# A change to a kernel

A Trainium2 kernel in Tile. Each change is traced through the code before it is run; then its result is given, and at the end why.

## The inputs

From the reference program:

~~~python
kernel_name = 'mk_rec_standalone_d1_rec_5a0562'
def setup_inputs(seed: int = 0):
    np.random.seed(seed)
    _w = jnp.asarray
    def _rec_inputs():
        import jax
        import jax.numpy as jnp
        _rk = jax.random.key(seed)
        r_x = -0.000520686 + 1.00062 * jax.random.normal(jax.random.fold_in(_rk, 1), (1024, 64, 16), jnp.float32)
        return r_x
    r_x = _rec_inputs()
    def _L0_rec_setup():
        import jax, jax.numpy as jnp
        import numpy as np
        B, F, E = (2048, 64, 16)
        CROSS = [128, 128, 128]
        def _cin_forward(x, Ws, bs, fc_w, fc_b, split_half=True):
            x0 = x
            h = x
            xs = []
            n = len(Ws)
            for i in range(n):
                z = jnp.einsum('bfe,bge->bfge', x0, h)
                Bn, f0, fh, e = z.shape
                z = z.reshape(Bn, f0 * fh, e)
                y = jnp.einsum('oc,bce->boe', Ws[i], z) + bs[i][None, :, None]
                if split_half and i != n - 1:
                    half = y.shape[1] // 2
                    x_i, h = (y[:, :half, :], y[:, half:, :])
                else:
                    x_i, h = (y, y)
                xs.append(x_i)
            pooled = jnp.sum(jnp.concatenate(xs, axis=1), axis=2)
            return pooled @ fc_w.T + fc_b
        key = jax.random.key(seed)
        ks = jax.random.split(key, 16)
        x = jax.random.normal(ks[0], (B, F, E), dtype=jnp.float32)
        prev = F
        ws, bs = ([], [])
        fc_in = 0
        for i, out_ch in enumerate(CROSS):
            in_ch = F * prev
            s = 1.0 / np.sqrt(in_ch)
            ws.append(jax.random.uniform(ks[1 + 2 * i], (out_ch, in_ch), jnp.float32, -s, s))
            bs.append(jax.random.uniform(ks[2 + 2 * i], (out_ch,), jnp.float32, -s, s))
            if i != len(CROSS) - 1:
                out_ch //= 2
            prev = out_ch
            fc_in += prev
        sfc = 1.0 / np.sqrt(fc_in)
        fc_w = jax.random.uniform(ks[10], (1, fc_in), jnp.float32, -sfc, sfc)
        fc_b = jax.random.uniform(ks[11], (1,), jnp.float32, -sfc, sfc)
        return {'x': x, 'W0': ws[0], 'b0': bs[0], 'W1': ws[1], 'b1': bs[1], 'W2': ws[2], 'b2': bs[2], 'fc_w': fc_w, 'fc_b': fc_b}
    _L0_rec_all = _L0_rec_setup()
    _L0_rec_in = {k: v for k, v in _L0_rec_all.items() if k in ('W0', 'b0', 'W1', 'b1', 'W2', 'b2', 'fc_w', 'fc_b', )}
    del _L0_rec_all
    return {
        "r_x": r_x,
        "L0_rec_W0": _L0_rec_in["W0"],
        "L0_rec_b0": _L0_rec_in["b0"],
        "L0_rec_W1": _L0_rec_in["W1"],
        "L0_rec_b1": _L0_rec_in["b1"],
        "L0_rec_W2": _L0_rec_in["W2"],
        "L0_rec_b2": _L0_rec_in["b2"],
        "L0_rec_fc_w": _L0_rec_in["fc_w"],
        "L0_rec_fc_b": _L0_rec_in["fc_b"],
    }
~~~

## The kernel

This version passes the check below.

~~~python
from contextlib import ExitStack
import concourse.bass as bass
import concourse.tile as tile
from concourse import mybir
from concourse._compat import with_exitstack
F32 = mybir.dt.float32
AF = mybir.ActivationFunctionType
ALU = mybir.AluOpType
AX = mybir.AxisListType
F = 64
E = 16
B = 1024
CB = 32
N = CB * E
H2 = N // 2
NCH = B // CB
NI = 4
NJ = 4
NT = NI * NJ
XR = 128 + NI
EXT = 96
HEAD = [2, 3, 0, 1]
NF = len(HEAD)
KEPT = HEAD[-2:]
NV = 200
FIRST = 4
SQ = slice(96, 128)
@with_exitstack
def cin_kernel(ctx, tc, xra, xrb, wh, w0r, w1h, w2t, wx1, wx0, vec, out):
    nc = tc.nc
    ctx.enter_context(tc.manual_schedule())
    const = ctx.enter_context(tc.tile_pool(name="const", bufs=1))
    setup = ctx.enter_context(tc.tile_pool(name="setup", bufs=1))
    xp = ctx.enter_context(tc.tile_pool(name="xp", bufs=3))
    zp = ctx.enter_context(tc.tile_pool(name="zp", bufs=12))
    sp = ctx.enter_context(tc.tile_pool(name="sp", bufs=2))
    ps = ctx.enter_context(tc.tile_pool(name="ps", bufs=2, space=bass.MemoryType.PSUM))
    dr = ctx.enter_context(tc.tile_pool(name="dr", bufs=1, space=bass.MemoryType.DRAM))
    halves = [slice(0, F), slice(F, 128)]
    def const_tile(name, shape):
        return const.tile(shape, F32, tag=name, name=name)
    def z_tile(name):
        return zp.tile([128, NI, N], F32, tag="z", name=name)
    def flat_tile(name):
        return z_tile(name).rearrange("p i n -> p (i n)")
    def set_tile(name):
        return setup.tile([128, NI * N], F32, tag="set", name=name)
    vs = const_tile("vs", [128, NV])
    nc.scalar.dma_start(out=vs, in_=vec)
    fc2, bh1, bh2 = vs[:, 0:1], vs[:, 1:2], vs[0:64, 2:3]
    bcol, fcol, fcb = vs[:, 3:5], vs[:, 5:7], vs[:, 7:8]
    w0ds, fcr = vs[:, 8:72], vs[:, 72:200]
    fv2 = const_tile("fv2", [128, 32])
    nc.scalar.copy(fv2, fc2.to_broadcast([128, 32]))
    v0w = const_tile("v0w", [128, 2, F])
    v1w = const_tile("v1w", [128, 2, F])
    misc = ps.tile([128, N], F32, tag="acc", name="misc", bufs=4)
    zeros = nc.const_aps.tensor(0.0, [128, 128])
    for n in (128,) * 6 + (64,):
        nc.tensor.matmul(misc[:, 0:n], zeros, zeros[:, 0:n], start=True, stop=True)
    shift = const_tile("shift", [128, 96])
    nc.gpsimd.memset(shift, 0.0)
    for base in (0, 64, -64):
        nc.gpsimd.affine_select(
            out=shift, in_=shift, compare_op=ALU.not_equal, fill=1.0, base=base,
            pattern=[[-1, 96]], channel_multiplier=1,
        )
    ones = const_tile("ones", [128, 2])
    nc.gpsimd.memset(ones, 0.0)
    nc.gpsimd.memset(ones[0:64, 0:1], 1.0)
    nc.gpsimd.memset(ones[64:128, 1:2], 1.0)
    w_all = const_tile("w_all", [128, NT, 192])
    w_sq = const_tile("w_sq", [128, 192])
    res = const_tile("res", [128, 128])
    xas, xbs, xxs, xrs, sqs = {}, {}, {}, {}, {}
    def load_xa(c, at=slice(0, NI)):
        if c not in xas or at.start == 0:
            xas[c] = xp.tile([128, NI, N], F32, tag="xa", name=f"xa_{c}")
        nc.sync.dma_start(
            out=xas[c][:, at, :],
            in_=bass.AP(
                tensor=xra.tensor, offset=c * XR * N + at.start * N,
                ap=[[N, 128], [1, (at.stop - at.start) * N]],
            ),
        )
    def load_xb(c, first=NJ):
        xb = xp.tile([128, NJ, N], F32, tag="xb", name=f"xb_{c}")
        for at in (slice(0, first), slice(first, NJ)):
            if at.start < NJ:
                nc.sync.dma_start(out=xb[:, at, :], in_=xrb[c, :, at, :])
        xbs[c] = [xb[:, j, :] for j in range(NJ)]
    def load_shared(first):
        xr = xrs[first] = sp.tile([128, 2, N], F32, tag="xr", name=f"xr_{first}")
        for k in (first // 2, first // 2 + 1):
            xxs[k] = sp.tile([128, N], F32, tag="xx", name=f"xx_{k}", bufs=4)
        for n in range(4):
            c = first + n
            nc.sync.dma_start(
                out=xr[32 * n : 32 * n + 32],
                in_=bass.AP(
                    tensor=xra.tensor, offset=c * XR * N, ap=[[N, 32], [32 * N, 2], [1, N]]
                ),
            )
            nc.sync.dma_start(out=xxs[c // 2][halves[c % 2]], in_=xra[c, 0:F])
        sqs[first] = sp.tile([128, N], F32, tag="sq", name=f"sq_{first}")
        nc.scalar.activation(sqs[first], xr[:, 0, :], AF.Square)
    def load_chunk(c):
        load_xa(c)
        load_xb(c)
    c0, c1, c2, c3 = HEAD
    w0t = z_tile("w0t")
    w2s = [flat_tile(f"w2_{k}") for k in range(2)]
    w1s = set_tile("w1s")
    load_xa(c0, slice(0, 1))
    load_xa(c0, slice(1, 4))
    nc.sync.dma_start(out=w0t[:, 0, :], in_=wh)
    load_xa(c1, slice(0, 1))
    nc.sync.dma_start(out=w0t[:, 1:NJ, :], in_=w0r)
    load_xa(c1, slice(1, 4))
    w0s = [w0t[:, j, :].rearrange("p (i v g) -> p i v g", v=2, g=F) for j in range(NJ)]
    xb_gps = xp.tile([128, NJ, N], F32, tag="xb", name="xb_gps")
    for k in range(2):
        nc.sync.dma_start(out=w2s[k], in_=w2t[k])
    nc.sync.dma_start(out=w1s, in_=w1h)
    load_xa(c2)
    load_xb(c2, 1)
    def shifted(c, j, tag):
        xbs.setdefault(c, {})[j] = ps.tile(
            [128, N], F32, tag=tag, name=f"xp_{c}_{j}", bufs=4 if tag == "acc" else 2
        )
    def shift_pair(c, js):
        for r, j in enumerate(js):
            for h in range(2):
                at = 4 * (j + 1) + 16 * h
                nc.tensor.matmul(
                    xbs[c][j][halves[h]], shift[halves[r], at : at + F],
                    xas[c][halves[r], 0, :], start=True, stop=True,
                )
    for j, tag in enumerate(("y", "y", "set", "acc")):
        shifted(c0, j, tag)
    shift_pair(c0, (0, 1))
    shift_pair(c0, (2, 3))
    acc = const_tile("acc", [128, 2, NCH // 2, CB])
    hb = const_tile("hb", [128, NF // 2, N])
    accs, uus, zs, ys, parts = {}, {}, {}, {}, {}
    def new_acc(c, n=N, tag="acc"):
        if c == NCH - 1:
            parts[c] = [
                (ps.tile([128, H2], F32, tag=tag, name=f"acc_{c}_{n}", bufs=bufs), cols)
                for n, (tag, bufs, cols) in enumerate(
                    (("acc", 4, slice(0, H2)), ("set", 2, slice(H2, N)))
                )
            ]
            return
        accs[c] = ps.tile([128, n], F32, tag=tag, name=f"acc_{c}", bufs=4 if tag == "acc" else 2)
    def product(c, j, first=0, last=NI, engine=nc.vector):
        if first == 0:
            zs[c, j] = z_tile(f"z_{c}_{j}")
        at = slice(first, last)
        engine.tensor_tensor(
            zs[c, j][:, at, :], xas[c][:, at, :],
            xbs[c][j].unsqueeze(1).to_broadcast([128, last - first, N]), ALU.mult,
        )
        if j == NJ - 1:
            nc.scalar.activation(zs[c, j][SQ, 0, :], xas[c][SQ, 0, :], AF.Square)
    def w_cols(c):
        return slice(64, 192) if c % 2 else slice(0, 128)
    def tiles(j):
        return (1, 2, 3, 0) if j == NJ - 1 else range(NI)
    def pieces(c):
        return parts[c] if c in parts else [(accs[c], slice(0, N))]
    def contract(c, j, piece=0):
        acc_c, cols = pieces(c)[piece]
        for i in tiles(j):
            t = j * NI + i
            nc.tensor.matmul(
                acc_c, w_all[:, t, w_cols(c)], zs[c, j][:, i, cols],
                start=(t == 0 and c % 4 < 2), stop=(t == NT - NI and c % 4 >= 2),
            )
    def contract_shared(first):
        chunks = range(first, first + 4)
        ends = chunks if first == 0 else chunks[:2]
        for k in (first // 2, first // 2 + 1):
            ys[k] = ps.tile([128, N], F32, tag="y", name=f"y_{k}")
        groups = {c: slice(32 * (c % 4), 32 * (c % 4) + 32) for c in chunks}
        for m in range(2):
            for c, at in groups.items():
                n, xr = c % 2, xrs[first][groups[c], m]
                for acc_c, cols in pieces(c):
                    nc.tensor.matmul(
                        acc_c[halves[1 - n]], v1w[at, m], xr[:, cols],
                        start=(m == 0 and c not in ends), stop=False,
                        tile_position=(at.start, 64 * (1 - n)),
                    )
                nc.tensor.matmul(
                    ys[c // 2][halves[n]], v0w[at, m], xr, start=(m == 0), stop=(m == 1),
                    tile_position=(at.start, 64 * n),
                )
        for c, at in groups.items():
            for acc_c, cols in pieces(c):
                for n in range(2):
                    h = n == c % 2
                    nc.tensor.matmul(
                        acc_c[halves[n]], w_sq[at, w_cols(c)][:, 64 * n : 64 * n + 64],
                        sqs[first][at, cols], start=h and (first == 0 or c not in ends),
                        stop=(c in ends), tile_position=(at.start, 64 * n),
                    )
    def half_contract(c, *js, last=None):
        for j in js:
            for i in tiles(j):
                t = j * NI + i
                for n in range(2):
                    nc.tensor.matmul(
                        accs[c][halves[n]], w_all[:, t, 0:64],
                        zs[c, j][:, i, n * H2 : (n + 1) * H2],
                        start=(t == 0), stop=(j == last and i == tiles(j)[-1]),
                    )
    def keep_h1(c):
        for n in range(2):
            nc.scalar.activation(
                hb[halves[c % 2], c // 2, n * H2 : (n + 1) * H2], accs[c][halves[n]],
                AF.Identity, bias=bh1[halves[n]],
            )
    def head_q(k, j):
        for i in tiles(j):
            t = j * NI + i
            for c in (2 * k, 2 * k + 1):
                nc.tensor.matmul(
                    accs[c][halves[1 - c % 2]], w_all[:, t, 64:128], zs[c, j][:, i, :],
                    start=(t == 0), stop=False,
                )
    def uu_tile(k):
        if k not in uus:
            uus[k] = sp.tile([128, 2, N], F32, tag="uu", name=f"uu_{k}")
        return uus[k]
    def factors(c, which=slice(0, 1)):
        uu = uu_tile(c // 2)[halves[c % 2], 0, :]
        h = halves[c % 2]
        for acc_c, cols in pieces(c)[which]:
            q = sp.tile([128, N], F32, tag="q", name=f"q_{c}_{cols.start}")
            nc.scalar.copy(q[h, cols], acc_c[64 - h.start : 128 - h.start])
            if c in HEAD:
                hc = hb[h, c // 2, :]
                nc.vector.tensor_tensor(hc, acc_c[h], hc, ALU.add)
                nc.vector.tensor_tensor(uu, hc, q[h], ALU.mult)
                continue
            nc.vector.scalar_tensor_tensor(
                uu[:, cols], acc_c[h], bh1[h], q[h, cols], ALU.add, ALU.mult
            )
    def x_v0x(k):
        nc.vector.scalar_tensor_tensor(uu_tile(k)[:, 1, :], ys[k], cx, xxs[k], ALU.add, ALU.mult)
    def sums(k, rows=slice(0, 128), of=slice(0, 2), half=slice(0, CB)):
        nc.vector.tensor_reduce(
            acc[rows, of, k, half],
            uus[k][rows, of, E * half.start : E * half.stop].rearrange("p k (b e) -> p k b e", e=E),
            AX.X,
            ALU.add,
        )
    def h1_weights(j, other=None):
        nc.vector.tensor_tensor(
            w_all[:, j * NI : (j + 1) * NI, 0:64], w0s[j][:, :, 0, :],
            w0s[j][:, :, 1, :] if other is None else other, ALU.add,
        )
    new_acc(c0, H2)
    nc.scalar.copy(xb_gps[:, 0, :], xbs[c0][1])
    xbs[c0][1] = xb_gps[:, 0, :]
    for i in (0, 2):
        product(c0, 1, i, i + 2, engine=nc.gpsimd)
    w0p = ps.tile([128, 2, NI, F], F32, tag="set", name="w0p")
    w0q = misc.rearrange("p (j i g) -> p j i g", i=NI, g=F)
    w0o = [w0p[:, 0], w0p[:, 1], w0q[:, 0], w0q[:, 1]]
    product(c0, 0, 0, 1)
    product(c0, 0, 1, 2)
    nc.scalar.copy(w0o[0], w0s[0][:, :, 1, :])
    h1_weights(0, w0o[0])
    product(c0, 0, 2, NI)
    nc.scalar.copy(w0o[1], w0s[1][:, :, 1, :])
    product(c0, 2, 0, 2)
    h1_weights(1, w0o[1])
    product(c0, 2, 2, NI)
    for j in (2, 3):
        nc.scalar.copy(w0o[j], w0s[j][:, :, 1, :])
    nc.vector.memset(w0o[3][SQ, 0, :], 0.0)
    for j in (2, 3):
        h1_weights(j, w0o[j])
    half_contract(c0, 0)
    for j, tag in ((0, "y"), (3, "acc"), (1, "y"), (2, "set")):
        shifted(c1, j, tag)
    shift_pair(c1, (0, 3))
    half_contract(c0, 1)
    shift_pair(c1, (1, 2))
    new_acc(c1, H2)
    nc.scalar.copy(xb_gps[:, 1, :], xbs[c1][3])
    xbs[c1][3] = xb_gps[:, 1, :]
    product(c0, 3)
    load_chunk(c3)
    half_contract(c0, 2, 3, last=3)
    keep_h1(c0)
    for j in range(NJ - 1):
        product(c1, j)
    product(c1, NJ - 1, engine=nc.gpsimd)
    v2r = flat_tile("v2r")[:, 0:1024].rearrange("p (n c) -> p n c", n=2)
    v2t = res[:, 0:F]
    for n in range(2):
        pv = ps.tile([128, 512], F32, tag=("set", "y")[n], name=f"pv2_{n}")
        for k in range(4):
            nc.tensor.matmul(
                pv[32 * k : 32 * k + 32], fv2, w2s[n][:, k * 512 : (k + 1) * 512],
                start=True, stop=True,
                tile_position=(0, 32 * k),
            )
        nc.vector.transpose(v2r[:, n, :], pv)
    v2q = v2r.rearrange("p n (s r) -> p (n s) r", r=32)[:, :, 0]
    for h in range(2):
        at = slice(32 * h, 32 * h + 32)
        nc.vector.tensor_copy(v2t[halves[h], at], v2q[halves[h]])
        nc.scalar.copy(v2t[halves[1 - h], at], v2q[halves[h]])
    half_contract(c1, 0, 3, 1)
    m_sb = z_tile("m_sb")
    pms = [
        ps.tile([128, N], F32, tag=tag, name=f"pm_{m}", bufs=4 if tag == "acc" else 2)
        for m, tag in enumerate(("acc", "set", "y", "y"))
    ]
    for m in (0, 1):
        for n in range(2):
            for h in range(2):
                nc.tensor.matmul(
                    pms[m + 2 * n][halves[h ^ n]], v2t[halves[h]],
                    w1s[halves[h], (m + 2 * n) * N : (m + 2 * n + 1) * N], start=True, stop=True,
                )
    cx = const_tile("cx", [128, 1])
    pcx = ps.tile([128, 1], F32, tag="acc", name="pcx", bufs=4)
    for to in halves:
        nc.tensor.matmul(pcx[to], v2t[0:64], bh2, start=True, stop=True)
    xb2 = ps.tile([128, N], F32, tag="set", name=f"xp_{c2}_{NJ - 1}")
    nc.scalar.copy(xb2, xbs[c2][NJ - 1])
    xbs[c2][NJ - 1] = xb2
    for m in (0, 2, 1, 3):
        nc.scalar.copy(m_sb[:, m, :], pms[m])
    half_contract(c1, 2, last=2)
    md = dr.tile([EXT, EXT, F], F32, tag="md", name="md")
    row = EXT * F
    def m_ap(f1, f2, dims):
        return bass.AP(tensor=md.tensor, offset=md.offset + f1 * row + f2 * F, ap=dims)
    m_rows = m_sb.rearrange("p m c -> p (m c)")
    for half, queue in enumerate((nc.sync, nc.scalar)):
        queue.dma_start(
            out=m_ap(0, 32 * half, [[row, F], [1, 32 * F]]), in_=m_rows[halves[half]]
        )
    nc.sync.dma_start(out=m_ap(64, 32, [[row, 32], [1, 32 * F]]), in_=m_rows[64:96])
    nc.sync.dma_start(out=m_ap(32, 64, [[row, 32], [1, 32 * F]]), in_=m_rows[32:64])
    nc.sync.dma_start(out=m_ap(64, 64, [[row, 32], [1, 4 * F]]), in_=m_rows[0:32, 0 : 4 * F])
    nc.sync.dma_start(
        out=m_ap(64, 68, [[row, 4], [4 * F, 7], [1, 4 * F]]),
        in_=m_rows[0:4, 4 * F :].rearrange("p (k c) -> p k c", c=4 * F),
    )
    for j in (0, 1):
        xb3 = ps.tile([128, N], F32, tag="y", name=f"xp_{c3}_{j}")
        nc.scalar.copy(xb3, xbs[c3][j])
        xbs[c3][j] = xb3
    nc.scalar.copy(cx, pcx)
    keep_h1(c1)
    new_acc(c2, H2)
    for j in range(NJ):
        product(c2, j)
    product(c3, NJ - 1, engine=nc.gpsimd)
    half_contract(c2, *range(NJ), last=3)
    ms = set_tile("ms").rearrange("p (v t g) -> p v t g", v=2, g=F)
    def skewed(f1, f2, dims):
        at = len(dims) - 2
        return m_ap(f1, f2, dims[:at] + [[row + F, F]] + dims[at:])
    queues = (nc.sync, nc.scalar)
    def read_columns(j, queue, half):
        queue.dma_start(
            out=ms[halves[half], 1, j * NI : (j + 1) * NI],
            in_=skewed(0, 16 * half + 4 * (j + 1), [[row, NI], [1, F]]),
        )
    def read_rows(js, queue, half):
        queue.dma_start(
            out=ms[halves[half], 0].rearrange("p (j i) g -> p j (i g)", i=NI)[:, js],
            in_=skewed(
                16 * half + 4 * (js.start + 1), 0, [[4 * row, js.stop - js.start], [1, NI * F]]
            ),
        )
    for half, queue in enumerate(queues):
        read_rows(slice(0, 1), queue, half)
        read_columns(0, queue, half)
        read_rows(slice(1, NJ), queue, half)
    new_acc(c3, H2)
    for j in range(NJ - 1):
        product(c3, j)
    keep_h1(c2)
    half_contract(c3, 0, 3, 1, 2, last=2)
    for j in range(1, NJ):
        for half in range(2):
            read_columns(j, nc.scalar if half and j == 2 else nc.sync, half)
    dg = res[:, F:128]
    nc.sync.dma_start(out=dg[SQ], in_=m_ap(32, 32, [[row + F, 32], [1, F]]))
    nc.sync.dma_start(out=w_sq[:, 64:128], in_=m_ap(0, 0, [[0, 4], [row + F, 32], [1, F]]))
    def q_weights(j):
        at = slice(j * NI, (j + 1) * NI)
        nc.vector.tensor_tensor(w_all[:, at, 64:128], ms[:, 0, at], ms[:, 1, at], ALU.add)
    keep_h1(c3)
    for j in range(NJ):
        q_weights(j)
    nc.vector.tensor_copy(w_all[SQ, (NJ - 1) * NI, 64:128], dg[SQ])
    nc.scalar.copy(w_all[:, :, 128:192], w_all[:, :, 0:64])
    for to in (slice(0, 64), slice(128, 192)):
        nc.scalar.copy(w_sq[:, to], w0ds)
    for c in KEPT:
        new_acc(c, tag="set")
    for j in range(NJ):
        head_q(0, j)
    cst = const_tile("cst", [128, 1])
    made = set()
    def load_products(c, other=None):
        for n in (c,) if other is None else (c, other):
            if n not in made:
                load_chunk(n)
                if n % 4 == 1:
                    load_shared(n - 1)
                made.add(n)
        for j in range(NJ):
            product(c, j)
    def weigh(w, fc, out):
        nk, n = out.shape[-1], fc.shape[-1]
        w = w.rearrange("p (k c) -> p k c", c=n)
        nc.vector.tensor_tensor(w, w, fc.unsqueeze(1).to_broadcast([128, nk, n]), ALU.mult)
        nc.vector.tensor_reduce(out, w, AX.X, ALU.add)
    def to_groups(w, part):
        for at in range(0, 128, 32):
            for n in range(2):
                for m in range(2):
                    q = 64 * n + 32 * m
                    nc.scalar.copy(
                        w[at : at + 32, m, 32 * n : 32 * n + 32], part[q : q + 32]
                    )
    load_products(FIRST)
    w1x = set_tile("w1x")
    nc.sync.dma_start(out=w1x, in_=wx1)
    v1h = shift[:, 0:32]
    weigh(w1x, fcr[:, 64:128], v1h)
    to_groups(v1w, v1h)
    load_products(FIRST + 1)
    def v0_weights():
        w0x = flat_tile("w0x")
        nc.sync.dma_start(out=w0x, in_=wx0)
        v0h = shift[:, 32:64]
        weigh(w0x, fcr[:, 0:64], v0h)
        to_groups(v0w, v0h)
    NP = NCH // 2
    QP = NP // 4
    res = res.rearrange("p (k b) -> p k b", b=CB)
    outs = out.rearrange("(k h b) o -> h k (b o)", h=2, b=CB)
    def pool(k0, k1, part=0, **flags):
        g, at = k0 // QP, slice(k0 % QP, (k1 - 1) % QP + 1)
        nc.tensor.matmul(
            po[32 * g : 32 * g + 2, at, :], ones, acc[:, part, k0:k1, :],
            tile_position=(0, 32 * g), skip_group_check=True, **flags,
        )
    def finish(k0, k1, queue):
        g, at = k0 // QP, slice(k0 % QP, (k1 - 1) % QP + 1)
        rows = slice(32 * g, 32 * g + 2)
        nc.scalar.activation(
            res[rows, at, :], po[rows, at, :], AF.Identity, bias=cst[rows]
        )
        queue.dma_start(out=outs[:, k0:k1, :], in_=res[rows, at, :])
    order = [4, 5, 6, 7, 2, 3] + list(range(8, NCH))
    for s, c in enumerate(order):
        k, head = c // 2, c in HEAD
        if order[s - 1] in HEAD and not head:
            for n in range(NF // 2):
                x_v0x(n)
            for n in HEAD:
                factors(n)
                if n % 2:
                    sums(n // 2)
        if 0 < s < len(order) - 2 and s not in (2, 3):
            load_products(*order[s + 2 : s + (4 if s == 6 else 3)])
        if s in (2, 3):
            if s == 2:
                for n in order[4:6]:
                    load_chunk(n)
                load_shared(0)
            for j in (0, 1) if s == 2 else (2, 3):
                for n in order[4:6]:
                    product(n, j)
        if s == len(HEAD) + 5:
            pc = ps.tile([128, 1], F32, tag="set", name="pc")
            for j in range(2):
                nc.tensor.matmul(
                    pc, fcol[:, j : j + 1].to_broadcast([128, 128]), bcol[:, j : j + 1],
                    start=(j == 0), stop=(j == 1),
                )
            nc.scalar.activation(cst, pc, AF.Identity, bias=fcb, scale=float(E))
        if not head:
            if c % 4 < 2:
                new_acc(c)
            for j in range(NJ):
                contract(c, j)
        elif c % 2:
            for n in (c - 1, c):
                new_acc(n)
            for j in range(NJ):
                head_q(k, j)
            contract_shared(0)
        if c % 4 == 1 and not head:
            for n in (1, 2):
                new_acc(c + n)
            contract_shared(c - 1)
        if s == 0:
            v0_weights()
            load_products(order[2], order[3])
        if c == HEAD[0] or c % 4 in (0, 3) and s and order[s - 1] not in HEAD:
            factors(order[s - 1])
            if order[s - 1] % 2:
                sums(order[s - 1] // 2)
        elif c % 4 == 2 and not head:
            factors(c - 2)
            factors(c - 1)
            x_v0x(k - 1)
            x_v0x(k)
            sums(k - 1)
    po = ps.tile([128, QP, CB], F32, tag="set", name="po")
    quarters = [(k, min(k + QP, NP - 1)) for k in range(0, NP, QP)]
    sums(NP - 1, of=slice(1, 2))
    sums(NP - 1, slice(0, 64), slice(0, 1))
    factors(NCH - 1)
    sums(NP - 1, slice(64, 128), slice(0, 1), slice(0, CB // 2))
    done = acc[:, :, 0 : NP - 1, :]
    nc.vector.tensor_tensor(done[:, 0], done[:, 0], done[:, 1], ALU.add)
    for j in range(NJ):
        if j == 2:
            for at in quarters:
                pool(*at, start=True, stop=True)
            pool(NP - 1, NP, 1, start=True, stop=False)
        contract(NCH - 1, j, 1)
    for at in quarters:
        finish(*at, nc.sync)
    factors(NCH - 1, slice(1, 2))
    sums(NP - 1, slice(64, 128), slice(0, 1), slice(CB // 2, CB))
    pool(NP - 1, NP, start=False, stop=True)
    finish(NP - 1, NP, nc.scalar)
def kernel(r_x, L0_rec_W0, L0_rec_b0, L0_rec_W1, L0_rec_b1, L0_rec_W2, L0_rec_b2, L0_rec_fc_w, L0_rec_fc_b):
    import numpy as np
    import concourse.bacc as bacc
    from concourse.bass_utils import run_bass_kernel_spmd as run
    p = np.arange(128)[:, None]
    t = np.arange(NT)[None, :]
    f = (p % F + t % NI) % F
    g = (p % F + 16 * (p // F) + 4 * (t // NI + 1)) % F
    x = np.asarray(r_x).reshape(NCH, CB, F, E).transpose(0, 2, 1, 3).reshape(NCH, F, N)
    xra = x[:, np.arange(XR) % F]
    xrb = x[:, g[:, ::NI]]
    w0 = np.asarray(L0_rec_W0).reshape(128, F, F)
    w1 = np.asarray(L0_rec_W1).reshape(128, F, F)
    w2 = np.asarray(L0_rec_W2).reshape(128, F, F)
    w0p = np.stack([w0[64:, f, g], w0[64:, g, f]]).transpose(2, 3, 0, 1)
    d = np.arange(32)
    w0p[SQ, NT - NI, 0] = w0[64:, 32 + d, 32 + d].T
    w0p = w0p.reshape(128, NJ, N)
    w1q = w1[64:].reshape(64, 2, 2, 16 * F)
    w1q = np.stack([w1q[:, :, 0], w1q[:, ::-1, 1]], axis=2).transpose(1, 0, 2, 3).reshape(128, 32 * F)
    b0, b1, b2 = (np.asarray(b) for b in (L0_rec_b0, L0_rec_b1, L0_rec_b2))
    fc = np.asarray(L0_rec_fc_w)[0]
    vec = np.concatenate([
        np.stack([
            fc[128:], np.tile(b0[64:], 2), np.tile(b1[64:], 2), np.concatenate([b0[:64], b1[:64]]),
            b2, fc[:128], fc[128:], np.full(128, np.asarray(L0_rec_fc_b)[0]),
        ], axis=1),
        np.tile(w0[64:, d, d].T, (4, 1)),
        np.tile(fc[:128], (128, 1)),
    ], axis=1)
    def summed(w):
        return w.reshape(w.shape[0], F, 2, 32).transpose(2, 1, 3, 0).reshape(128, -1)
    ins = {
        "xra": xra,
        "xrb": xrb,
        "wh": w0p[:, 0],
        "w0r": w0p[:, 1:],
        "w1h": w1q,
        "w2t": w2.reshape(128, 2, 2, 16, 2, 32).transpose(2, 0, 1, 4, 3, 5).reshape(2, 128, 32 * F),
        "wx1": summed(w1[:64]),
        "wx0": summed(w0[:64]),
        "vec": vec,
    }
    nc = bacc.Bacc("TRN2", target_bir_lowering=False, num_devices=1)
    arrays, args = {}, []
    for name, a in ins.items():
        a = np.ascontiguousarray(a)
        arrays[f"in_{name}"] = a
        args.append(nc.dram_tensor(f"in_{name}", a.shape, mybir.dt.from_np(a.dtype), kind="ExternalInput").ap())
    o = nc.dram_tensor("out_0", (B, 1), F32, kind="ExternalOutput").ap()
    with tile.TileContext(nc) as tc:
        cin_kernel(tc, *args, o)
    r = run(nc, [arrays], core_ids=[0])
    return r.results[0]["out_0"]
~~~

## The check

Each version is built for the chip and then run in the instruction-level simulator with its race detector on. The run must end, and the outputs must be finite and agree with the reference within bounds. A version can fail by a data race, a semaphore race, a deadlock, NaN or inf, wrong values, a read of memory that it has not written, or a refusal by the build. The simulator fills memory that was never written with NaN and refuses most reads of bytes that still belong to an earlier tile. Tile gives a tile its slot at its first write; tiles of one tag take their slots in the order in which the code first writes them, while other ready work may be reordered; a deadlock over slots is found when the kernel is built.

## Change 1, to the kernel above

~~~diff
--- before.py
+++ after.py
@@ -73,14 +73,14 @@
     w_sq = const_tile("w_sq", [128, 192])
     res = const_tile("res", [128, 128])
     xas, xbs, xxs, xrs, sqs = {}, {}, {}, {}, {}
-    def load_xa(c, at=slice(0, NI)):
-        if c not in xas or at.start == 0:
+    def load_xa(c, at=slice(0, NI), rows=slice(0, 128)):
+        if c not in xas:
             xas[c] = xp.tile([128, NI, N], F32, tag="xa", name=f"xa_{c}")
         nc.sync.dma_start(
-            out=xas[c][:, at, :],
+            out=xas[c][rows, at, :],
             in_=bass.AP(
-                tensor=xra.tensor, offset=c * XR * N + at.start * N,
-                ap=[[N, 128], [1, (at.stop - at.start) * N]],
+                tensor=xra.tensor, offset=(c * XR + rows.start + at.start) * N,
+                ap=[[N, rows.stop - rows.start], [1, (at.stop - at.start) * N]],
             ),
         )
     def load_xb(c, first=NJ):
@@ -111,9 +111,11 @@
     w0t = z_tile("w0t")
     w2s = [flat_tile(f"w2_{k}") for k in range(2)]
     w1s = set_tile("w1s")
-    load_xa(c0, slice(0, 1))
-    load_xa(c0, slice(1, 4))
+    for rows in halves:
+        load_xa(c0, slice(0, 1), rows)
     nc.sync.dma_start(out=w0t[:, 0, :], in_=wh)
+    load_xa(c0, slice(1, 2))
+    load_xa(c0, slice(2, 4))
     load_xa(c1, slice(0, 1))
     nc.sync.dma_start(out=w0t[:, 1:NJ, :], in_=w0r)
     load_xa(c1, slice(1, 4))
@@ -262,17 +264,17 @@
             w0s[j][:, :, 1, :] if other is None else other, ALU.add,
         )
     new_acc(c0, H2)
+    w0p = ps.tile([128, 2, NI, F], F32, tag="set", name="w0p")
+    w0q = misc.rearrange("p (j i g) -> p j i g", i=NI, g=F)
+    w0o = [w0p[:, 0], w0p[:, 1], w0q[:, 0], w0q[:, 1]]
+    nc.scalar.copy(w0o[0], w0s[0][:, :, 1, :])
+    h1_weights(0, w0o[0])
     nc.scalar.copy(xb_gps[:, 0, :], xbs[c0][1])
     xbs[c0][1] = xb_gps[:, 0, :]
     for i in (0, 2):
         product(c0, 1, i, i + 2, engine=nc.gpsimd)
-    w0p = ps.tile([128, 2, NI, F], F32, tag="set", name="w0p")
-    w0q = misc.rearrange("p (j i g) -> p j i g", i=NI, g=F)
-    w0o = [w0p[:, 0], w0p[:, 1], w0q[:, 0], w0q[:, 1]]
     product(c0, 0, 0, 1)
     product(c0, 0, 1, 2)
-    nc.scalar.copy(w0o[0], w0s[0][:, :, 1, :])
-    h1_weights(0, w0o[0])
     product(c0, 0, 2, NI)
     nc.scalar.copy(w0o[1], w0s[1][:, :, 1, :])
     product(c0, 2, 0, 2)
~~~

### Trace

1. The diff, hunk by hunk.
 - `load_xa`: gains `rows`; the tile is created only when `c not in xas` (before: also when `at.start == 0`); the destination becomes `xas[c][rows, at, :]`; the source offset becomes `(c * XR + rows.start + at.start) * N`, with a row count of `rows.stop - rows.start`. Tag "xa", bufs=3.
 - Head loads: c0's block 0 comes as two DMAs of 64 partitions; the load of `wh` moves before c0's blocks 1 to 3, which are now split as slice(1,2) and slice(2,4). All on `nc.sync`.
 - Setup: `w0p` (tag "set", PSUM), `w0q`, `w0o`, the ScalarE copy into `w0o[0]` and `h1_weights(0, ...)` move ahead of the copy into `xb_gps` and of the GpSimd products.

2. Is the source address of each split load right? Row r of `xra[c]` holds x[r % 64]; block i on partition p is row p + i. The old offset c*XR*N + at.start*N with partition step N and a contiguous run of (stop-start)*N gives partition p, block i at row p + i. The new offset adds rows.start, so partition rows.start + q reads row rows.start + q + at.start + i. For rows 64..128, at 0..1: offset (c*132 + 64)*512, 64 rows, rows 64..127. For slice(2,4): rows p+2 and p+3, at most 130, below XR = 132. For the default call: at.start 0, run 4*512, identical to before. Destination `[64, 1, 512]` against source `[64, 512]`: the same style as the old `[128, 1, 512]` against `[128, 512]`. The element counts match, 64*512 each.

3. Does the new `if c not in xas` ever reuse a stale tile? `xas` gains a key at the first load of c and never loses it. A second full load of the same c would now write the old tile. HEAD = [2,3,0,1]: loads of 2 (four calls, one tile), 3 (two calls), 0 by `load_xa(c2)`, 1 by `load_chunk(c3)`. Later: order is [4,5,6,7,2,3,8,...]. `load_products(4)` and `(5)` load 4 and 5. At s=0, `load_products(order[2], order[3])` loads 6 and 7 and multiplies 6. At s=1 it is `load_products(order[3])`: 7 is in `made`, so no load. At s=2 `order[4:6]` = 2, 3 go through `load_chunk(2)` and `load_chunk(3)` directly, without `made`.

4. So chunks 2 and 3 are loaded twice: are 2 and 3 already in `xas`? Yes, from the head: c0 = 2 and c1 = 3. Before the change `at.start == 0` made a fresh tile on the reload. Now `load_xa(2)` finds the key and writes `xas[2]`, the tile allocated first of all under tag "xa", with bufs=3. How many xa tiles came between? Allocation order: 2, 3, 0, 1, 4, 5, 6, 7, then the reload. With three slots, one of tiles xa_2, xa_3 and xa_0 must be released before xa_1's first write.

5. When does the release of xa_2 happen? Tile puts a release after all accessors of a tile. The accessors of xa_2 now include the late DMA and the products at s=2 and s=3 (`product(n, j)` for n in 2, 3, reading `xas[n]`). The `zs` tiles for these are fresh, but `xas[2]` is the same tile object. Its release therefore depends on the second load and on the products at s=2 and 3, far down the program. Likewise xa_3: loaded and multiplied in the head, reloaded at s=2.

6. Does that stop the build? Slots of tag "xa": slot A by xa_2, slot B by xa_3, slot C by xa_0. xa_0 is loaded in the head (`load_xa(c2)`), multiplied by `product(c2, j)`, and its last access is there unless chunk 0 is reloaded: `order` has no 0 or 1 and `load_products` never receives them; head `factors` use `hb` and accumulators. So slot C is freed and can serve xa_1, then xa_4, 5, 6, 7 in turn. A and B stay held until the products at s=3. Does one circulating slot suffice? xa_1 waits for products of 0; xa_4 waits for products of 1; xa_5 for products of 4; xa_6 for 5; xa_7 for 6. Each chunk's products must then finish without needing a later chunk's xa tile.

7. Test this against the other orders. Products of 1: `product(c3, NJ - 1, engine=nc.gpsimd)` and j 0..2 later; these write z tiles. zp has 12 slots. In program order everything before `load_products(4)`'s load has been written, and xa_4's first writer comes after all readers of xa_1. Likewise `load_products(5)` comes after the products of 4. At s=0: `load_products(order[2], order[3])` with c=6, other=7: the loop `for n in (c, other)` does load_chunk(6) then load_chunk(7), both before `product(6, j)`. xa_7's load is issued on `nc.sync` before the products of 6 in the text.

8. Does xa_7's load then wait on the products of 6, which come after it? Its slot options: A held by xa_2 (until s=3), B by xa_3 (until s=3), C held by xa_6, whose readers `product(6, j)` come later in the text. With `manual_schedule`, the text order sets each queue's order. xa_7's load is on `nc.sync`; products of 6 are on VectorE. They depend on `load_xb(6)`, issued on sync before xa_7's load, so that cycle alone could be open: VectorE could run the multiplies of product(6) and ScalarE its `AF.Square`, then C is released, then xa_7 loads. Next in the sync queue are `load_xb(7)` and everything else. Is there a cycle elsewhere? Products of 6 need z slots, which free as earlier chunks are contracted: contraction of 4 sits on TensorE at s=0, before the products of 6 in the text.

9. Trace s=2: `load_chunk(2)` writes xa_2 (no slot needed), `load_chunk(3)` likewise; `load_xb` makes fresh xb tiles. Is the rotation under a tag strict? If slot reuse goes round robin, xa_1 must take A, which xa_2 holds until products at s=3, and those follow z contraction of chunk 1 in the text: a certain cycle. If any free slot serves, the order in step 8 must hold: product(6) reads `xas[6]` and precedes s=2, so xa_7 eventually gets C. Then xa_8 (s=4, `load_products(order[6], order[7])` for s=4 and later) comes after products at s=3, when A and B are free.

10. One correction to step 9: s=4's `load_products(order[6])` is c=8; A, B free by then. So under a free-pool allocator no printed cycle closes on "xa"; only a rotating one deadlocks. The tool statement says a tile receives its slot at first write and that first writes under a tag go in text order; the pool page speaks of slots from a free pool.

11. Does the reload itself race or give wrong data? The second load rewrites identical values in xa_2 (rows p + i of the same chunk), ordered after earlier readers by Tile's access history. Values would be right.

12. The moved setup block. `w0p` under PSUM "set" (2 bufs): xp_2_2 was allocated earlier with "set", then w0p; the order of first writes in that tag is unchanged. `new_acc(c0, H2)` takes "acc". `misc` was written by the warm-up matmuls; `w0q` is only a view of it. The copy into `w0o[0]` reads `w0t[:, 0]`, loaded by `wh`. `h1_weights(0)` writes `w_all[:, 0:4, 0:64]` reading one PSUM operand and one SBUF operand, legal for VectorE. ScalarE now waits on `wh` before `xb_gps`; sync issues `wh` after the c0 block-0 loads, with no wait on ScalarE in between. No cycle.

13. First matmuls: `shift_pair(c0, ...)` reads `xas[c0][halves[r], 0, :]` for both halves, all 128 partitions written by the two half loads. Products of c0 need blocks 1 and 2..3, loaded by the two later DMAs. All bytes are written first.

14. Weighing. The split loads, offsets and moved weights all close. The remaining point is the dictionary test: chunks 2 and 3 are reloaded by `load_chunk` at s=2 into tiles whose tag has three slots and five or more later tiles. The lifetimes of xa_2 and xa_3 stretch across xa_0, xa_1, xa_4 to xa_7. With xa_7 loaded ahead of the products of 6 and two slots pinned, the schedule must place a first write whose slot frees only after instructions that come later in the text. At xa_7's first write, A, B and C all have pending readers later in text; no cycle through them is shown, but the forecast is a slot deadlock found at the build.

Verdict before the run: it deadlocks (chance of passing: 7 in 100).

### Result

The version deadlocked.

~~~text
DeadlockException: Deadlock detected!
Tile xa_1_201 (needed by I-202, InstDMACopy from kernel.py::79) is waiting for a slot of tag 'xa' of pool 'xp' (bufs=3); all of that tag's slots are held by xa_0_127, xa_2_113, xa_3_119.
If the tiles on a line above must be live at the same time, raise bufs= for their tag or give some of them another tag.
  line 596, in kernel: with tile.TileContext(nc) as tc:
~~~

## Trying a fix

Steps 4 and 5 found it: the reloads of chunks 2 and 3 keep xa_2_113 and xa_3_119 in two of the three xa slots; xa_0_127 holds the third, so xa_1_201 gets none. The test `c not in xas` needs a second clause that gives each reload a fresh tile.

~~~diff
--- before.py
+++ after.py
@@ -75,5 +75,5 @@
     xas, xbs, xxs, xrs, sqs = {}, {}, {}, {}, {}
     def load_xa(c, at=slice(0, NI), rows=slice(0, 128)):
-        if c not in xas:
+        if c not in xas or at.start == rows.start == 0:
             xas[c] = xp.tile([128, NI, N], F32, tag="xa", name=f"xa_{c}")
         nc.sync.dma_start(
~~~

Only a load that starts at block 0 and partition 0 makes a tile. The second half load of chunk 2, with `rows.start` 64, and the later block loads stay on the first tile, while the reloads get new ones, so xa_2 is released after its head products. The moved setup keeps the first-write order of tag set, and ScalarE waits only for `wh`, issued earlier on `nc.sync`. A hidden second fault remains a small risk. Chance of passing: 93 in 100.

The patched version passed the check.

The run, not made on a chip, confirms that fresh tiles on reload cure the deadlock; no extra order is added and the split loads and moved setup stay, neither tested alone. "needs a second clause" is too strong: each chunk's first load starts at block 0, partition 0, so `at.start == rows.start == 0` would suffice alone. "ScalarE waits only for `wh`" fits the moved copy; the `xb_gps` copy also awaits `shift_pair`.

## Why change 1 failed

Tile generates a tile's release behind all its accessors, so a reload into an old tile postpones that release to the reload's own readers. Before the change, `at.start == 0` gave each reload a tile of its own, and chunk 2's first slot came free after its early products.

Steps 4 and 5 have this right; step 6 then counts on chunk 0's slot coming free in time. `load_chunk(c3)` stands before `product(c2, j)`, which reads chunk 0's tile. A likely closing chain: product j=3 of chunk 0 ends in a ScalarE `AF.Square` reading `xas[c2]`. It stands behind `nc.scalar.copy(xb3, xbs[c3][j])`, which needs the data of `load_xb(c3)`, issued on `nc.sync` behind the blocked load of chunk 1. That load waits for a slot, so the third slot cannot be freed first.

On a chip. The build stops while the instructions are being ordered, so no program exists and nothing reaches a chip.

The trace in hindsight. The outcome was forecast correctly, but at the wrong tile. Steps 4 and 5 decided it: the reload reuses xa_2 and xa_3 and stretches their lives.

Step 6 is false where it says "slot C is freed and can serve xa_1". The message shows xa_0 still holding it when I-202 needs it.

Step 9 misreads `load_products(order[6], order[7])`: at s=4 the slice is order[6:7], chunk 8 alone, as step 10 itself corrects. Its "so xa_7 eventually gets C" falls with step 6, since the one slot left never gets past xa_0.

Step 10 is false: "no printed cycle closes on "xa"". The stop is at xa_1, and a ScalarE chain through `xb3` likely closes it.

Step 14 names "xa_7's first write"; the build stops earlier, at xa_1. The result does not settle the doubt about the pool: with all three slots held, a rotating allocator and a free pool would both have no slot for xa_1.

To carry over. When a change alters the condition under which a cached tile is created anew, list every later reload of the same key; each one that reuses the tile extends its life to the last reader of the reload, and until then the tile must be counted against `bufs` at each first write under that tag.
